# A change to a kernel

A Trainium2 kernel in raw Bass. Each change is traced through the code before it is run; then its result is given, and at the end why.

## The kernel

This version passes the check below. Parts that the changes do not touch are left out, as marked.

~~~python
import math
from contextlib import ExitStack
import concourse.bass as bass
from concourse import mybir
P = 128
F32 = mybir.dt.float32
I32 = mybir.dt.int32
U32 = mybir.dt.uint32
ALU = mybir.AluOpType
ACT = mybir.ActivationFunctionType
AX = mybir.AxisListType
EPS = 1e-5
GT = 4
# ... lines 14 to 60 stand in the diff
    NT = src.shape[1]
    NG = NT // GT
    DK = D // P
    NE, _, H = w1.shape
    HK = H // P
    R = D + 2
    NJ_ALL = (2 * NP + NE * (P - 1)) // P
    CAP = NP + P
# ... lines 69 to 78 stand in the diff
        return nc.values_load_multi_w_load_instructions(row, engines=[engine], min_val=0, max_val=most, **check)[1]
    unchecked = {"skip_runtime_bounds_check_because": "worked out on the chip from node numbers, within these bounds"}
    with ExitStack() as ctx:
        def sb(name, shape, dt=F32):
            return ctx.enter_context(nc.sbuf_tensor(name, shape, dt))
        def sem(name):
            return ctx.enter_context(nc.semaphore(name))
        bank = [ctx.enter_context(nc.psum_tensor(f"bank{i}", [P, 512], F32)) for i in range(8)]
        turned_b, hidden_b, result_b, sums_b, product_b, small_b = bank[2:8]
# ... lines 88 to 91 left out
        w1_of = [heap[:, behind + s * DK * H:behind + (s + 1) * DK * H].rearrange("p (k h) -> p k h", k=DK) for s in range(XW)]
        behind += XW * DK * H
        hid = [heap[:, behind + s * H:behind + (s + 1) * H].rearrange("p (k t) -> p k t", k=HK) for s in range(2)]
        assert behind + 2 * H <= NB * D
        agg = sb("agg", [P, NB + 1, D + 1])
        ring = sb("ring", [P, GS * GT, D + 1])
        onehot = sb("onehot", [P, GS, GT, P])
# ... lines 99 to 103 left out
        wr_sb = sb("wr_sb", [P, DK, NE])
        br_sb = sb("br_sb", [P, NE])
# ... lines 106 to 122 left out
        inside = sb("inside", [P, NT])
# ... lines 124 to 127 left out
        block_i = sb("block_i", [1, NG], I32)
# ... lines 129 to 141 left out
        rows = [sb(f"rows{s}", [P, 2, R]) for s in range(XP)]
        slot_i = [sb(f"slot_i{s}", [P, 2], I32) for s in range(XP)]
        sums_t = [sb(f"sums_t{s}", [P, 2 * DK, P]) for s in range(2)]
        normal_t = [sb(f"normal_t{s}", [P, DK, P]) for s in range(2)]
# ... lines 146 to 149 left out
        logits = [sb(f"logits{s}", [P, NE]) for s in range(2)]
# ... lines 151 to 169 left out
        list_f = sb("list_f", [1, 2, NJ_ALL])
        list_i = sb("list_i", [1, NJ_ALL, 2], I32)
        end_i = sb("end_i", [1, NE], I32)
        spread = [sb(f"spread{c}", [P, NE]) for c in range(2)]
# ... lines 174 to 180 stand in the diff
        var_ready, root_ready, stats_ready, feat_ready = (sem(n) for n in ("var_ready", "root_ready", "stats_ready", "feat_ready"))
        table_out = sem("table_out")
        trash_out = sem("trash_out")
        base_ready, base_bc, miss_sum, miss_bc, miss_ready = (
            sem(n) for n in ("base_ready", "base_bc", "miss_sum", "miss_bc", "miss_ready"))
        chain = sem("chain")
        gathered = [sem(f"gathered{q}") for q in range(GS)]
        hot_ready, summed, added = (sem(n) for n in ("hot_ready", "summed", "added"))
# ... lines 189 to 191 left out
        class Pass:
            def __init__(self, name, planned):
                self.planned = planned
                def one(n):
                    return sem(f"{name}_{n}")
                def ring_of(n, depth):
                    return [sem(f"{name}_{n}{s}") for s in range(depth if planned else 1)]
                self.sums_set = one("sums_set")
                self.sums_turned = one("sums_turned")
                self.sums_copied = one("sums_copied")
                self.produced = one("produced")
                self.x1_set = one("x1_set")
                self.moments = one("moments")
                self.root = one("root")
                self.normal = one("normal")
                self.second = one("second")
                self.normal_turned = one("normal_turned")
                self.normal_copied = one("normal_copied")
# ... lines 210 to 214 left out
                self.acc_set = one("acc_set")
# ... lines 216 to 221 left out
                self.hidden = one("hidden")
                self.biased = one("biased")
                self.gelu = one("gelu")
                self.result = one("result")
# ... lines 226 to 230 left out
                self.c_choose = one("c_choose")
                self.c_place = one("c_place")
                self.c_list = one("c_list")
# ... lines 234 to 236 left out
                self.scattered = ring_of("scattered", XP)
                self.row_in = ring_of("row_in", XR)
                self.w1_in = ring_of("w1_in", XW)
            def slot(self, n, depth):
                return n % depth if self.planned else 0
            def use(self, n, depth):
                return n // depth + 1 if self.planned else n + 1
            def freed(self, n, depth):
                return max(n - depth + 1, 0) if self.planned else n
        main, again = Pass("p", True), Pass("r", False)
        d_hidden, d_biased, d_gelu, d_result, d_sum, d_share, d_out = (
            sem(n) for n in ("d_hidden", "d_biased", "d_gelu", "d_result", "d_sum", "d_share", "d_out"))
        LAST = NB - 1
# ... lines 250 to 261 stand in the diff
        @block.sync
        def _(sp):
            def hold(s, v):
                if isinstance(v, int) and v == 0:
                    return
                sp.wait_ge(s, v)
                if not isinstance(v, int):
                    sp.sem_inc(gate_sp, 1)
# ... lines 270 to 282 left out
            sp.dma_start(wr_sb[:, :, :], w_r.rearrange("(k p) n -> p k n", p=P)).then_inc(small_in, 16)
            sp.dma_start(br_sb[:, :], b_r.broadcast_to([P, NE])).then_inc(small_in, 16)
# ... lines 285 to 288 left out
            sp.dma_start(rows_tab[NE * CAP:NE * CAP + P, :], empty_row[:, :]).then_inc(trash_out, 16)
            sp.wait_ge(table_out, 16 * LC_N)
            def load_nodes(S, n, b):
                s = S.slot(n, XF)
                hold(S.normal, S.freed(n, XF))
# ... lines 294 to 296 left out
            def store_x1(S, n, b):
                s = S.slot(n, XF)
                hold(S.x1_set, n + 1)
                sp.dma_start(nodes(out, b), xf[s][:, :]).then_inc(S.x1_out[s], 16)
            def all_placed(S, n):
                if S.planned:
                    for m in range(max(n - XP + 1, 0), n + 1):
                        sp.wait_ge(S.scattered[m % XP], 32 * (m // XP + 1))
                else:
                    sp.wait_ge(S.scattered[0], 32 * (n + 1))
            def close_lists(S, n_lists):
                sp.wait_ge(S.listed, n_lists)
                for e0 in range(0, NE, 4):
                    ends = load_values(mybir.EngineType.SP, end_i[0:1, e0:e0 + 4], NE * CAP - P, **unchecked)
                    for end in ends:
                        sp.dma_start(rows_tab[bass.ds(end, P), :], empty_row[:, :]).then_inc(S.ends_out, 16)
                sp.wait_ge(S.ends_out, 16 * NE)
            def load_w1(e):
                w = (NJ + e) % XW
                hold(main.hidden, min(NJ + e - XW + 1, NJ))
# ... lines 317 to 329 stand in the diff
            for k in range(HK):
                sp.dma_start(w2_sb[:, k, :, :], w2[:, k * P:(k + 1) * P, :].rearrange("e p d -> p e d")).then_inc(w2_in, 16)
            sp.dma_start(b1_sb[:, :, :], b1).then_inc(b_in, 16)
# ... lines 333 to 344 stand in the diff
                        if c == len(lists) - 1:
# ... lines 346 to 352 stand in the diff
            sp.dma_start(nodes(out, 0), xf[LAST % XF][:, :]).then_inc(d_out, 16)
            sp.wait_ge(trash_out, 32)
            sp.wait_ge(d_out, 16)
            n_miss = sp.value_load(missed_i[0:1, 0:1], min_val=0, max_val=2 * NT * P)
            with sp.If(n_miss > 0):
                sp.wait_ge(edges_done, 1)
                load_nodes(again, 0, 0)
                store_x1(again, 0, 0)
                with sp.Fori(1, NB) as n:
                    load_nodes(again, n, n)
# ... lines 363 to 371 stand in the diff
                if isinstance(v, int) and v == 0:
                    return
                pool.wait_ge(s, v)
                if not isinstance(v, int):
                    pool.sem_inc(gate_pool, 1)
# ... lines 377 to 381 left out
            pool.iota(caps[:, :], [[CAP, NE + 1]], base=0, channel_multiplier=0, **precise).then_inc(consts, 1)
# ... lines 383 to 401 left out
            def gather(t):
                g, q = NG - 1 - t, t % GS
                if t >= GS:
                    pool.wait_ge(summed, t - GS + 1)
                for i in range(GT):
                    k = g * GT + i
                    pool.indirect_dma_start(ring[:, q * GT + i, 0:D], None, table,
                                            bass.IndirectOffsetOnAxis(src_sb[:, k:k + 1], 0)).then_inc(gathered[q], 16)
            def scatter_rows(S, n):
                s = S.slot(n, XP)
                hold(S.second, n + 1)
                hold(S.rows_set, n + 1)
                for c in range(2):
                    pool.indirect_dma_start(rows_tab, bass.IndirectOffsetOnAxis(slot_i[s][:, c:c + 1], 0),
                                            rows[s][:, c, :], None).then_inc(S.scattered[s], 16)
            def x1_stored(S, n):
                if S.planned:
# ... lines 419 to 422 left out
            def add_rows(S, j):
                hold(S.y_added, 16 * j)
                hold(S.y_set, j + 1)
                pool.indirect_dma_start(out, bass.IndirectOffsetOnAxis(row[S.slot(j, XR)][:, D + 1:R].bitcast(I32), 0),
                                        y_out[S.slot(j, XY)][:, :], None, compute_op=ALU.add).then_inc(S.y_added, 16)
            pool.wait_ge(src_in, 16)
            pool.wait_ge(table_out, 16 * LC_N)
            pool.wait_ge(ring_ones, 1)
            seen = -1
# ... lines 432 to 441 stand in the diff
                        pool.wait_ge(trash_out, 32)
                    add_rows(main, j)
            pool.wait_ge(main.y_added, 16 * NJ)
            n_miss = pool.value_load(missed_i[0:1, 0:1], min_val=0, max_val=2 * NT * P)
            with pool.If(n_miss > 0):
                with pool.Fori(0, NT) as t:
                    pool.wait_ge(m_sum, NB * t + 1)
                    pool.tensor_copy(idx[:, 0:1], src_sb[:, bass.ds(t, 1)]).then_inc(m_idx, 1)
                    pool.wait_ge(m_idx, t + 1)
                    pool.sem_inc(gate_pool, 1)
                    pool.indirect_dma_start(ring[:, 0, 0:D], None, table,
                                            bass.IndirectOffsetOnAxis(idx[:, 0:1], 0)).then_inc(m_gathered, 16)
                scatter_rows(again, 0)
                with pool.Fori(1, NB) as n:
                    scatter_rows(again, n)
# ... lines 457 to 462 left out
        def _(act):
            def hold(s, v):
                if isinstance(v, int) and v == 0:
                    return
                act.wait_ge(s, v)
                if not isinstance(v, int):
                    act.sem_inc(gate_act, 1)
# ... lines 470 to 474 left out
            for c in range(LC_N):
                lo, hi = first_of[c], first_of[c + 1]
                act.wait_ge(stats_ready, c + 1)
                for b in range(lo, hi):
                    act.activation(xs[:, b, :], xs[:, b, :], ACT.Identity, bias=nmr[:, b:b + 1],
# ... lines 480 to 483 left out
            def copy_sums(S, n):
                hold(S.produced, S.freed(n, 2))
                hold(S.sums_turned, n + 1)
                act.copy(sums_t[S.slot(n, 2)][:, :, :], sums_b[:, :].rearrange("p (k t) -> p k t", k=2 * DK)).then_inc(S.sums_copied, 1)
            def root(S, n):
                s = S.slot(n, 2)
                hold(S.moments, n + 1)
                act.activation(nscale[s][:, :], nmv[s][:, 1:2], ACT.Sqrt, bias=eps_2[:, 0:1], scale=1.0 + EPS).then_inc(S.root, 1)
            def second_row(S, n):
                s = S.slot(n, XP)
                hold(S.normal, n + 1)
                act.copy(rows[s][:, 1, 0:D], rows[s][:, 0, 0:D]).then_inc(S.second, 1)
            def copy_normal(S, n):
                hold(S.routed, S.freed(n, 2))
                hold(S.normal_turned, n + 1)
# ... lines 499 to 505 stand in the diff
                s = S.slot(n, 2)
                hold(S.lead_set, n + 1)
                act.activation(share[s][:, :], lead[s][:, :], ACT.Tanh, scale=0.5).then_inc(S.shared, 1)
            def copy_row(S, j):
                s = S.slot(j, 2)
                hold(S.hidden, S.freed(j, 2))
                hold(S.row_turned, j + 1)
                for k in range(DK):
                    last = act.activation(row_t[s][:, k, :], turned_b[:, k * P:(k + 1) * P], ACT.Identity,
                                          bias=gb_sb[:, 1, k:k + 1], scale=gb_sb[:, 0, k:k + 1])
                last.then_inc(S.row_copied, 1)
            def gelu(S, j):
                s = S.slot(j, 2)
                hold(S.biased, j + 1)
                act.activation(hid[s], hid[s], ACT.Gelu).then_inc(S.gelu, 1)
            def dense_gelu(e):
# ... lines 522 to 543 stand in the diff
                def finish_again(n):
                    copy_sums(again, n)
                    root(again, n)
                    second_row(again, n)
                    copy_normal(again, n)
                    shares(again, n)
                def tile_again(j):
                    copy_row(again, j)
                    gelu(again, j)
# ... lines 553 to 559 left out
        def _(pe):
            def hold(s, v):
                if isinstance(v, int) and v == 0:
                    return
                pe.wait_ge(s, v)
                if not isinstance(v, int):
                    pe.sem_inc(gate_pe, 1)
# ... lines 567 to 569 left out
            pe.matmul(product_b[:, 0:NG], ones[0:1, :], base_f, start=True, stop=True).then_inc(base_bc, 1)
            pe.wait_ge(miss_sum, 1)
            pe.matmul(small_b[0:1, 0:1], n_missed[:, 0:1], ones[:, 0:1], start=True, stop=True).then_inc(miss_bc, 1)
            pe.wait_ge(ring_ones, 1)
            def turn(to, rows_of):
                for k in range(DK):
                    last = pe.transpose(to[:, k * P:(k + 1) * P], rows_of[:, k * P:(k + 1) * P], ident[:, :])
                return last
            def group(t):
                q = t % GS
                pe.wait_ge(hot_ready, t + 1)
                pe.wait_ge(gathered[q], 16 * GT * (t // GS + 1))
                if t >= 2:
                    pe.wait_ge(added, t - 1)
                for i in range(GT):
# ... lines 585 to 596 stand in the diff
                    turn(sums_b[:, 0:D], sums_again)
                turn(sums_b[:, D:2 * D], ff[s]).then_inc(S.sums_turned, 1)
            def product(S, n):
# ... lines 600 to 605 stand in the diff
                    pe.matmul(product_b[:, D:2 * D], t[:, k, :], wn_sb[:, k, :], start=(k == 0), stop=(k == DK - 1))
                for k in range(DK):
                    pe.matmul(product_b[:, 0:D], t[:, DK + k, :], ws_sb[:, k, :], start=(k == 0), stop=False)
# ... lines 609 to 632 stand in the diff
                hold(S.row_copied, S.freed(j, 1))
                turn(turned_b, row[S.slot(j, XR)]).then_inc(S.row_turned, 1)
            def hidden(S, j):
                w = S.slot(j, XW)
                hold(S.row_copied, j + 1)
                hold(S.w1_in[w], 16 * DK * S.use(j, XW))
                hold(S.biased, S.freed(j, 1))
                for c in range(HK):
                    for k in range(DK):
                        last = pe.matmul(hidden_b[:, c * P:(c + 1) * P], w1_of[w][:, k, c * P:(c + 1) * P],
                                         row_t[S.slot(j, 2)][:, k, :], start=(k == 0), stop=(k == DK - 1))
                last.then_inc(S.hidden, 1)
            def results(S, j):
                s = S.slot(j, 2)
                hold(S.gelu, j + 1)
                hold(S.c_y, S.freed(j, 1))
                e, = load_values(mybir.EngineType.PE, list_i[0:1, bass.ds(j, 1), 0], NE - 1, **unchecked)
                for k in range(HK):
                    last = pe.matmul(result_b[:, 0:D], hid[s][:, k, :],
                                     w2_sb[:, k, bass.ds(e, 1), :].rearrange("p o d -> p (o d)"), start=(k == 0), stop=(k == HK - 1))
                last.then_inc(S.result, 1)
            dense_hidden_b, dense_result_b = (hidden_b, bank[0]), (result_b, bank[1])
            def dense_hidden(e):
                w = (NJ + e) % XW
                if e == 0:
                    pe.wait_ge(main.normal_copied, NB)
                    pe.wait_ge(main.biased, NJ)
                pe.wait_ge(main.w1_in[w], 16 * DK * ((NJ + e) // XW + 1))
                if e >= 2:
                    pe.wait_ge(d_biased, e - 1)
                for c in range(HK):
                    for k in range(DK):
                        last = pe.matmul(dense_hidden_b[e % 2][:, c * P:(c + 1) * P], w1_of[w][:, k, c * P:(c + 1) * P],
                                         normal_t[LAST % 2][:, k, :], start=(k == 0), stop=(k == DK - 1))
                last.then_inc(d_hidden, 1)
            def dense_result(e):
                pe.wait_ge(d_gelu, e + 1)
                if e == 0:
                    pe.wait_ge(main.c_y, NJ)
                if e >= 2:
                    pe.wait_ge(d_sum, 2 * (e - 1))
                for k in range(HK):
                    last = pe.matmul(dense_result_b[e % 2][:, 0:D], hid[e % 2][:, k, :], w2_sb[:, k, e, :],
# ... lines 676 to 706 stand in the diff
            n_miss = pe.value_load(missed_i[0:1, 0:1], min_val=0, max_val=2 * NT * P)
            with pe.If(n_miss > 0):
                with pe.Fori(0, NT) as t:
                    pe.wait_ge(m_gathered, 16 * (t + 1))
# ... lines 711 to 717 left out
                def finish_again(n):
                    turn_sums(again, n, n)
                    product(again, n)
                    turn_normal(again, n)
                    router(again, n)
                    place(again, n)
                def tile_again(j):
                    turn_row(again, j)
                    hidden(again, j)
# ... lines 727 to 730 left out
                count(again, 0, NB - 1)
# ... lines 732 to 736 left out
        def _(dve):
            def hold(s, v):
                if isinstance(v, int) and v == 0:
                    return
                dve.wait_ge(s, v)
                if not isinstance(v, int):
                    dve.sem_inc(gate_dve, 1)
# ... lines 744 to 748 left out
            def linker(s, first, count):
                done = [0]
                def after(ins):
                    done[0] += 1
                    assert done[0] <= count
                    ins.then_inc(s, 1)
                    hold(s, first + done[0])
# ... lines 756 to 759 left out
            def moments_of(c):
                lo, hi = first_of[c], first_of[c + 1]
                dve.wait_ge(x_in[c], 16)
                for b in range(lo, hi):
                    last = dve.bn_stats(stats[:, b, :], xs[:, b, :])
                link(last)
                for b in range(lo, hi):
                    last = dve.bn_aggr(mv[:, b, :], stats[:, b, :])
# ... lines 768 to 798 left out
            link(dve.tensor_tensor(down[:, 1:NG], base_i[0:1, 1:NG], base_i[0:1, 0:NG - 1], ALU.is_lt))
            link(dve.tensor_reduce(fine[:, 0:1], down, AX.X, ALU.add))
            link(dve.tensor_tensor(n_missed[0:1, 0:1], n_missed[0:1, 0:1], fine[:, 0:1], ALU.add))
            link(dve.tensor_scalar(block_i[:, :], base_i[0:1, :], 7, None, ALU.arith_shift_right))
            for n in range(NB - 1):
                f, g = NB - 1 - n, NG - 1 - done_at[n]
                last = dve.tensor_copy(claim[:, f - 1:f], block_i[:, g:g + 1])
            link(last)
# ... lines 807 to 813 left out
            dve.tensor_copy(missed_i[:, :], small_b[0:1, 0:1]).then_inc(miss_ready, 1)
            dve.wait_ge(agg_zero, NB + 1)
            def one_hots(t):
                g, q = NG - 1 - t, t % GS
                if t >= GS:
                    dve.wait_ge(summed, t - GS + 1)
# ... lines 820 to 822 left out
            def add_sums(t, blk):
                g = NG - 1 - t
                dve.wait_ge(summed, t + 1)
                if t:
                    dve.wait_ge(added, t)
                for n, mask in ((0, in_first), (1, in_second)):
                    a = agg[:, bass.ds(blk + n, 1), :].rearrange("p o d -> p (o d)")
                    last = dve.scalar_tensor_tensor(out=a, in0=bank[t % 2][:, 0:D + 1], scalar=mask[:, g:g + 1],
                                                    in1=a, op0=ALU.mult, op1=ALU.add)
                last.then_inc(added, 1)
            def degrees(S, n, b):
# ... lines 834 to 840 stand in the diff
                after(dve.reciprocal(ninv[s][:, :], ninv[s][:, :]))
            def x1_sums(S, n):
                s, s2 = S.slot(n, XF), S.slot(n, 2)
                after = linker(S.c_sum, 2 * n, 2)
                hold(S.produced, n + 1)
                after(dve.scalar_tensor_tensor(out=xf[s][:, :], in0=product_b[:, D:2 * D], scalar=ninv[s2][:, 0:1], in1=xf[s][:, :],
                                               op0=ALU.mult, op1=ALU.add))
                dve.tensor_tensor(xf[s][:, :], xf[s][:, :], product_b[:, 0:D], ALU.add).then_inc(S.x1_set, 1)
                hold(S.x1_set, n + 1)
                after(dve.bn_stats(nstats[s2][:, :], xf[s][:, :]))
                dve.bn_aggr(nmv[s2][:, :], nstats[s2][:, :]).then_inc(S.moments, 1)
            def normal(S, n):
                s, s2, p = S.slot(n, XF), S.slot(n, 2), S.slot(n, XP)
                after = linker(S.c_scale, n, 1)
                hold(S.root, n + 1)
                after(dve.reciprocal(nscale[s2][:, :], nscale[s2][:, :]))
                hold(S.scattered[p], 32 * (S.use(n, XP) - 1))
                dve.tensor_scalar(rows[p][:, 0, 0:D], xf[s][:, :], nmv[s2][:, 0:1], nscale[s2][:, 0:1],
                                  ALU.subtract, ALU.mult).then_inc(S.normal, 1)
            def choose(S, n):
                s = S.slot(n, 2)
                after = linker(S.c_choose, 5 * n, 5)
# ... lines 863 to 869 stand in the diff
                after(dve.tensor_copy(top_f[s][:, :], top_i[s][:, 0:2]))
                after(dve.tensor_tensor(choice[s][:, :, :], iota[:, 0:NE].unsqueeze(1).broadcast_to([P, 2, NE]),
                                        top_f[s][:, :].unsqueeze(2).broadcast_to([P, 2, NE]), ALU.is_equal))
                dve.tensor_tensor(both[s][:, :], choice[s][:, 0, :], choice[s][:, 1, :], ALU.add).then_inc(S.chosen, 1)
            def slots(S, n, b):
                s, s2 = S.slot(n, XP), S.slot(n, 2)
                after = linker(S.c_place, 3 * n, 3)
                hold(S.placed, n + 1)
                after(dve.tensor_tensor(places[:, :], small_b[:, D + 16:D + 16 + NE], caps[:, 0:NE], ALU.add))
                after(dve.tensor_tensor(chosen_place[:, :, :], choice[s2][:, :, :],
                                        places[:, :].unsqueeze(1).broadcast_to([P, 2, NE]), ALU.mult))
                dve.tensor_tensor(placed_so_far[:, :], placed_so_far[:, :], both[s2][:, :], ALU.add).then_inc(S.acc_set, 1)
                after(dve.tensor_reduce(slot_f[:, :], chosen_place[:, :, :], AX.X, ALU.add))
                dve.tensor_copy(slot_i[s][:, :], slot_f[:, :])
                dve.tensor_copy(rows[s][:, :, D + 1].bitcast(I32), node_i[:, bass.ds(b, 1)].broadcast_to([P, 2]))
                hold(S.shared, n + 1)
                dve.scalar_tensor_tensor(out=rows[s][:, :, D], in0=signs[:, :], scalar=share[s2][:, 0:1], in1=half[:, :],
                                         op0=ALU.mult, op1=ALU.add).then_inc(S.rows_set, 1)
            def hand_out(S, c, first, upto_n, whole):
                k = upto_n - first
                after = linker(S.c_list, 12 * c, 12)
                dve.wait_ge(S.counted, c + 1)
                counts = small_b[0:1, D + 32:D + 32 + NE]
                if whole:
                    dve.tensor_tensor(end_i[:, :], counts, caps[0:1, 0:NE], ALU.add)
                    after(dve.tensor_scalar(full_i[:, :], counts, float(P - 1), None, ALU.add))
                else:
                    after(dve.tensor_copy(full_i[:, :], counts))
                after(dve.tensor_scalar(full_i[:, :], full_i[:, :], 7, None, ALU.arith_shift_right))
                after(dve.tensor_tensor(fresh[:, :], full_i[:, :], handed[:, :], ALU.subtract))
                after(dve.tensor_tensor_scan(upto[:, 1:], ones[0:1, 0:NE], fresh[:, :], 0.0, ALU.mult, ALU.add))
                after(dve.tensor_scalar(upto[:, 1:], upto[:, 1:], float(k), None, ALU.min))
                after(dve.tensor_tensor(fresh[:, :], handed[:, :], upto[:, 0:NE], ALU.subtract))
                dve.tensor_tensor(handed[:, :], fresh[:, :], upto[:, 1:], ALU.add)
                dve.tensor_copy(tile_0[:, NE:], caps[0:1, NE:])
                after(dve.scalar_tensor_tensor(out=tile_0[:, 0:NE], in0=fresh[:, :], scalar=float(P), in1=caps[0:1, 0:NE],
# ... lines 906 to 915 left out
                dve.tensor_scalar(list_i[:, first:upto_n, 1], list_f[:, 1, 0:k], float(NE * CAP), None, ALU.min).then_inc(S.listed, 1)
# ... lines 917 to 924 left out
            def weighted(S, j, e):
                y = y_out[S.slot(j, XY)]
                after = linker(S.c_y, j, 1)
                hold(S.y_added, 16 * S.freed(j, XY))
                hold(S.result, j + 1)
                after(dve.tensor_tensor(y[:, :], result_b[:, 0:D], b2_sb[:, bass.ds(e, 1), :].rearrange("p o d -> p (o d)"),
                                        ALU.add))
                dve.tensor_scalar(y[:, :], y[:, :], row[S.slot(j, XR)][:, D:D + 1], None, ALU.mult).then_inc(S.y_set, 1)
            dense_hidden_b, dense_result_b = (hidden_b, bank[0]), (result_b, bank[1])
            def dense_shares():
                s = LAST % 2
                dve.wait_ge(main.chosen, NB)
                dve.wait_ge(main.shared, NB)
                after = linker(d_share, 0, 3)
                after(dve.scalar_tensor_tensor(out=two_shares[:, :], in0=signs[:, :], scalar=share[s][:, 0:1], in1=half[:, :],
                                               op0=ALU.mult, op1=ALU.add))
                after(dve.tensor_scalar(spread[0][:, :], choice[s][:, 0, :], two_shares[:, 0:1], None, ALU.mult))
                after(dve.scalar_tensor_tensor(out=spread[1][:, :], in0=choice[s][:, 1, :], scalar=two_shares[:, 1:2],
                                               in1=spread[0][:, :], op0=ALU.mult, op1=ALU.add))
            def dense_bias(e):
                if e == 0:
                    dve.wait_ge(main.result, NJ)
# ... lines 947 to 951 left out
            def dense_sum(e):
                y = xf[LAST % XF][:, :]
# ... lines 954 to 957 left out
                dve.wait_ge(d_sum, 2 * e + 1)
                dve.wait_ge(d_result, e + 1)
                dve.scalar_tensor_tensor(out=y, in0=dense_result_b[e % 2][:, 0:D], scalar=spread[1][:, e:e + 1], in1=y,
# ... lines 961 to 989 stand in the diff
                    if e == 0:
# ... lines 991 to 1003 stand in the diff
                dve.wait_ge(main.y_added, 16 * NJ)
                with dve.Fori(0, NT) as t:
                    with dve.Fori(0, NB) as w:
                        dve.wait_ge(m_sum, NB * t + w + 1)
                        dve.tensor_scalar(onehot[:, 0, 0, :], iota[:, :], missed[:, bass.ds(t, 1)], None,
                                          ALU.is_equal).then_inc(m_hot, 1)
                        dve.wait_ge(m_hot, NB * t + w + 1)
                        m = missed[:, bass.ds(t, 1)]
                        dve.tensor_scalar(m, m, float(-P), None, ALU.add)
                        dve.wait_ge(m_sum, NB * t + w + 2)
                        a = agg[:, bass.ds(w, 1), :].rearrange("p o d -> p (o d)")
# ... lines 1015 to 1019 left out
                def finish_again(n):
                    degrees(again, n, n)
                    x1_sums(again, n)
                    normal(again, n)
                    choose(again, n)
                    slots(again, n, n)
# ... lines 1026 to 1069 left out
~~~

## The check

Each version is built for the chip and then run in the instruction-level simulator with its race detector on. The run must end, and the outputs must be finite and agree with the reference within bounds. A version can fail by a data race, a semaphore race, a deadlock, NaN or inf, wrong values, a read of memory that it has not written, or a refusal by the build. The simulator fills memory that was never written with NaN and refuses most reads of bytes that still belong to an earlier tile.

## Change 1, to the kernel above

~~~diff
--- before.py
+++ after.py
@@ -14,47 +14,62 @@
 GS = 4
 LC = 7
 CHUNKS = (3, *[LC] * 6, 4)
-AHEAD = 4
+AHEAD = 5
 XF = 3
-XP = 5
-XR = 9
+XP = 6
+XR = 10
 XW = 3
 XY = 6
-SCATTER_AT = 11
-ADD_AT = 8
-LATE_SCATTER_AT = 7
-LATE_ADD_AT = 5
 CONSTS = 17
 FIRST_LIST = 4
 LIST_STEP = 4
 FINISH_GAP = 3.45
 TILE_GAP = 1.75
+BLOCK_STEPS = {"turn": (0, 0), "copy": (1, 0), "product": (2, 1), "x1": (3, 1), "root": (3, 1), "normal": (4, 2),
+               "store": (4, 2), "second": (5, 2), "turn_normal": (5, 3), "copy_normal": (6, 3), "router": (7, 4),
+               "choose": (8, 4), "shares": (8, 4), "place": (9, 5), "slots": (10, 5), "count": (11, 6), "list": (12, 6),
+               "scatter": (13, 7)}
+TILE_STEPS = {"turn": (0, 0), "copy": (1, 0), "hidden": (2, 1), "bias": (3, 1), "gelu": (3, 1), "result": (4, 2),
+              "weigh": (5, 2), "add": (9, 5)}
 def plan(NB, NG, NE):
     done_at = []
     for n in range(NB - 1):
         g = int((NG * GT * P * math.sqrt((NB - 1 - n) / NB) - 1024) // (GT * P))
         done_at.append(NG - 1 - max(g, 0))
     done_at.append(NG - 1)
-    finish, scatter = [], []
-    for n in range(NB - 1):
-        finish.append(max(done_at[n] + 1, AHEAD + math.ceil(FINISH_GAP * n), finish[-1] + 3 if finish else 0))
-        scatter.append(finish[n] + (SCATTER_AT if n < NB - 4 else LATE_SCATTER_AT))
-    finish.append(NG)
+    late = NB - 3
+    block_at = {step: [] for step in BLOCK_STEPS}
+    for n in range(NB):
+        if n == NB - 1:
+            first = NG + 1
+        else:
+            first = max(done_at[n] + 2, AHEAD + math.ceil(FINISH_GAP * n), block_at["turn"][-1] + 3 if n else 0)
+        if n >= late:
+            first = max(first, *(block_at[step][-1] - at[1] for step, at in BLOCK_STEPS.items()))
+            if n == late:
+                first = max(first, block_at["choose"][-1] + 1 - BLOCK_STEPS["product"][1])
+        for step, at in BLOCK_STEPS.items():
+            block_at[step].append(first + at[n >= late])
     lists = []
     for n in [*range(FIRST_LIST, NB - 3, LIST_STEP), NB - 3]:
         lists.append((n, 2 * (n + 1) - (NE - 1)))
     lists.append((NB - 2, 2 * (NB - 1) + NE * (P - 1) // P))
-    begin, add, list_of = [], [], []
+    begin, tight, list_of = [], [], []
     at = 0.0
     for c, (n, upto) in enumerate(lists):
-        ready = scatter[n] + 2
-        late = c >= len(lists) - 3
+        ready = max(block_at["scatter"][n], block_at["list"][n]) + 2
         for j in range(len(begin), upto):
-            at = max(at + (1.0 if late else TILE_GAP), ready)
+            tight.append(c >= len(lists) - 3)
+            if tight[-1]:
+                gap = 1.0 if len(tight) > 1 and tight[-2] else TILE_STEPS["bias"][0] + 1 - TILE_STEPS["hidden"][1]
+            at = max(at + (gap if tight[-1] else TILE_GAP), ready)
             begin.append(math.ceil(at))
-            add.append(max(begin[-1] + (LATE_ADD_AT if late else ADD_AT), add[-1] if add else 0))
             list_of.append(c)
-    return done_at, finish, scatter, lists, begin, add, list_of
+    tile_at = {}
+    for step, off in TILE_STEPS.items():
+        tile_at[step] = [begin[j] + off[tight[j]] for j in range(len(begin))]
+    tile_at["add"] = [max(tile_at["add"][:j + 1]) for j in range(len(begin))]
+    return done_at, block_at, lists, tile_at, list_of
 def build(nc, x, src, dst, w_self, w_neigh, b_gnn, gamma, beta, w_r, b_r, w1, b1, w2, b2, out):
     NP, D = x.shape
     NB = NP // P
@@ -69,10 +84,10 @@
     first_of = [sum(CHUNKS[:c]) for c in range(len(CHUNKS) + 1)]
     LC_N = len(CHUNKS)
     assert first_of[-1] == NB and NG % GS == 0 and NJ_ALL <= P and DK == 2 and NE == 8
-    done_at, finish, scatter, lists, begin, add, list_of = plan(NB, NG, NE)
-    NJ = len(begin)
-    DENSE = NG + 4
-    END = max(add[-1] + 1, DENSE + NE + 1)
+    done_at, block_at, lists, tile_at, list_of = plan(NB, NG, NE)
+    NJ = len(list_of)
+    DENSE = max(block_at["router"][NB - 1], tile_at["hidden"][-1] + 1)
+    END = max(tile_at["add"][-1] + 1, DENSE + NE + 1)
     table = nc.dram_tensor("feature_table", [NP, D], F32, kind="Internal").ap()
     rows_tab = nc.dram_tensor("expert_rows", [NE * CAP + P, R], F32, kind="Internal").ap()
     def load_values(engine, row, most, **check):
@@ -174,7 +189,8 @@
         two_shares = sb("two_shares", [P, 2])
         row = [sb(f"row{s}", [P, R]) for s in range(XR)]
         row_t = [sb(f"row_t{s}", [P, DK, P]) for s in range(2)]
-        y_out = [sb(f"y_out{s}", [P, D]) for s in range(XY)]
+        in_scratch = NT // D
+        y_out = [inside[:, s * D:(s + 1) * D] for s in range(in_scratch)] + [sb(f"y_out{s}", [P, D]) for s in range(in_scratch, XY)]
         small_in, dst_in, src_in, w2_in, b_in = (sem(n) for n in ("small_in", "dst_in", "src_in", "w2_in", "b_in"))
         x_in = [sem(f"x_in{c}") for c in range(LC_N)]
         consts, agg_zero, ring_ones = (sem(n) for n in ("consts", "agg_zero", "ring_ones"))
@@ -250,12 +266,12 @@
         block = ctx.enter_context(nc.Block())
         def nodes(t, b):
             return t[bass.ds(b * P, P), :]
-        def in_slot(t):
-            return [j for j in range(NJ) if begin[j] == t]
-        def stage_in(t, k):
-            return [n for n in range(NB) if finish[n] + k == t]
-        def routed_in(t, k):
-            return [n for n in stage_in(t, k) if n < LAST]
+        def blocks_in(t, step, ahead=0):
+            return [n for n in range(NB) if block_at[step][n] - ahead == t]
+        def routed_in(t, step):
+            return [n for n in blocks_in(t, step) if n < LAST]
+        def tiles_in(t, step, ahead=0):
+            return [j for j in range(NJ) if tile_at[step][j] - ahead == t]
         def dense_in(t):
             return [e for e in range(NE) if DENSE + e == t]
         list_at = {n: c for c, (n, upto_n) in enumerate(lists)}
@@ -317,13 +333,15 @@
                 hold(d_hidden, max(e - XW + 1, 0))
                 for k in range(DK):
                     sp.dma_start(w1_of[w][:, k, :], w1[e, k * P:(k + 1) * P, :]).then_inc(main.w1_in[w], 16)
-            def load_tile(S, j):
-                s, w = S.slot(j, XR), S.slot(j, XW)
+            def load_rows(S, j):
+                s = S.slot(j, XR)
                 hold(S.y_added, 16 * S.freed(j, XR))
+                at, = load_values(mybir.EngineType.SP, list_i[0:1, bass.ds(j, 1), 1], NE * CAP, **unchecked)
+                sp.dma_start(row[s][:, :], rows_tab[bass.ds(at, P), :]).then_inc(S.row_in[s], 16)
+            def load_w1_of(S, j):
+                w = S.slot(j, XW)
                 hold(S.hidden, S.freed(j, XW))
                 e, = load_values(mybir.EngineType.SP, list_i[0:1, bass.ds(j, 1), 0], NE - 1, **unchecked)
-                at, = load_values(mybir.EngineType.SP, list_i[0:1, bass.ds(j, 1), 1], NE * CAP, **unchecked)
-                sp.dma_start(row[s][:, :], rows_tab[bass.ds(at, P), :]).then_inc(S.row_in[s], 16)
                 for k in range(DK):
                     sp.dma_start(w1_of[w][:, k, :], w1[bass.ds(e, 1), k * P:(k + 1) * P, :].rearrange("o p h -> p (o h)")).then_inc(S.w1_in[w], 16)
             load_nodes(main, 0, NB - 1)
@@ -333,12 +351,14 @@
             sp.dma_start(b2_sb[:, :, :], b2.broadcast_to([P, NE * D]).rearrange("p (e d) -> p e d", e=NE)).then_inc(b_in, 16)
             seen = -1
             for t in range(END):
-                for n in routed_in(t, 2):
+                for n in routed_in(t, "store"):
                     store_x1(main, n, NB - 1 - n)
-                for n in stage_in(t, -2):
+                for n in blocks_in(t, "turn", 2):
                     if n:
                         load_nodes(main, n, NB - 1 - n)
-                for j in in_slot(t + 2):
+                for j in tiles_in(t, "hidden", 2):
+                    load_w1_of(main, j)
+                for j in tiles_in(t, "turn", 2):
                     c = list_of[j]
                     if c > seen:
                         all_placed(main, lists[c][0])
@@ -346,7 +366,7 @@
                             close_lists(main, c + 1)
                         sp.wait_ge(main.listed, c + 1)
                         seen = c
-                    load_tile(main, j)
+                    load_rows(main, j)
             for e in range(NE):
                 load_w1(e)
             sp.wait_ge(d_sum, 2 * NE)
@@ -363,9 +383,11 @@
                     store_x1(again, n, n)
                 all_placed(again, NB - 1)
                 close_lists(again, 1)
-                load_tile(again, 0)
+                load_rows(again, 0)
+                load_w1_of(again, 0)
                 with sp.Fori(1, NJ_ALL) as j:
-                    load_tile(again, j)
+                    load_rows(again, j)
+                    load_w1_of(again, j)
         @block.gpsimd
         def _(pool):
             def hold(s, v):
@@ -432,10 +454,9 @@
             for t in range(END):
                 if t < NG:
                     gather(t)
-                for n in range(LAST):
-                    if scatter[n] == t:
-                        scatter_rows(main, n)
-                for j in [j for j in range(NJ) if add[j] == t]:
+                for n in routed_in(t, "scatter"):
+                    scatter_rows(main, n)
+                for j in tiles_in(t, "add"):
                     if list_of[j] > seen:
                         seen = list_of[j]
                         x1_stored(main, lists[seen][0])
@@ -499,7 +520,7 @@
                 if S.planned and n == 0:
                     act.wait_ge(small_in, 16 * 7)
                 for k in range(DK):
-                    last = act.activation(normal_t[S.slot(n, 2)][:, k, :], small_b[:, k * P:(k + 1) * P], ACT.Identity,
+                    last = act.activation(normal_t[S.slot(n, 2)][:, k, :], sums_b[:, k * P:(k + 1) * P], ACT.Identity,
                                           bias=gb_sb[:, 1, k:k + 1], scale=gb_sb[:, 0, k:k + 1])
                 last.then_inc(S.normal_copied, 1)
             def shares(S, n):
@@ -522,22 +543,22 @@
                 act.wait_ge(d_biased, e + 1)
                 act.activation(hid[e % 2], hid[e % 2], ACT.Gelu).then_inc(d_gelu, 1)
             for t in range(END):
-                for j in in_slot(t):
+                for n in blocks_in(t, "copy"):
+                    copy_sums(main, n)
+                for j in tiles_in(t, "copy"):
                     copy_row(main, j)
-                for j in in_slot(t - 1):
+                for j in tiles_in(t, "gelu"):
                     gelu(main, j)
-                for n in stage_in(t, 3):
+                for n in blocks_in(t, "copy_normal"):
                     copy_normal(main, n)
-                for n in stage_in(t, 4):
+                for n in blocks_in(t, "shares"):
                     shares(main, n)
                 for e in dense_in(t):
                     dense_gelu(e)
-                for n in stage_in(t, 1):
+                for n in blocks_in(t, "root"):
                     root(main, n)
-                for n in routed_in(t, 2):
+                for n in routed_in(t, "second"):
                     second_row(main, n)
-                for n in stage_in(t, 0):
-                    copy_sums(main, n)
             n_miss = act.value_load(missed_i[0:1, 0:1], min_val=0, max_val=2 * NT * P)
             with act.If(n_miss > 0):
                 act.wait_ge(edges_done, 1)
@@ -585,12 +606,15 @@
                     last = pe.matmul(bank[t % 2][:, 0:D + 1], onehot[:, q, i, :], ring[:, q * GT + i, :],
                                      start=(i == 0), stop=(i == GT - 1))
                 last.then_inc(summed, 1)
+            issued = {"sums": 0, "normal": 0, "product": 0, "router": 0, "count": 0}
             def turn_sums(S, n, b):
                 s = S.slot(n, XF)
+                hold(S.normal_copied, issued["normal"] if S.planned else n)
+                issued["sums"] += 1
                 hold(S.node_in[s], 32 * S.use(n, XF))
                 hold(S.sums_copied, S.freed(n, 1))
                 if S.planned:
-                    pe.wait_ge(added, finish[n])
+                    pe.wait_ge(added, max(done_at[n] + 1, block_at["turn"][n] - 1))
                     turn(sums_b[:, 0:D], agg[:, b, 0:D])
                 else:
                     hold(S.sums_set, n + 1)
@@ -600,6 +624,8 @@
                 t = sums_t[S.slot(n, 2)]
                 hold(S.sums_copied, n + 1)
                 hold(S.x1_set, S.freed(n, 1))
+                hold(S.c_choose, max(5 * issued["router"] - 4, 0) if S.planned else 5 * n)
+                issued["product"] += 1
                 if S.planned and n == 0:
                     pe.wait_ge(small_in, 16 * 7)
                 for k in range(DK):
@@ -609,24 +635,29 @@
                 pe.matmul(product_b[:, 0:D], ones[0:1, :], bg_sb[:, :], start=False, stop=True).then_inc(S.produced, 1)
             def turn_normal(S, n):
                 hold(S.normal, n + 1)
-                hold(S.acc_set, S.freed(n, 1))
-                if S.planned and n - 1 in list_at:
-                    pe.wait_ge(S.c_list, 12 * list_at[n - 1] + 1)
-                turn(small_b, rows[S.slot(n, XP)][:, 0, :]).then_inc(S.normal_turned, 1)
+                hold(S.sums_copied, issued["sums"] if S.planned else n + 1)
+                issued["normal"] += 1
+                turn(sums_b, rows[S.slot(n, XP)][:, 0, :]).then_inc(S.normal_turned, 1)
             def router(S, n):
                 hold(S.normal_copied, n + 1)
+                hold(S.x1_set, issued["product"] if S.planned else n + 1)
+                issued["router"] += 1
                 for k in range(DK):
-                    last = pe.matmul(small_b[:, D:D + NE], normal_t[S.slot(n, 2)][:, k, :], wr_sb[:, k, :],
+                    last = pe.matmul(product_b[:, 0:NE], normal_t[S.slot(n, 2)][:, k, :], wr_sb[:, k, :],
                                      start=(k == 0), stop=(k == DK - 1))
                 last.then_inc(S.routed, 1)
             def place(S, n):
                 hold(S.chosen, n + 1)
+                hold(S.acc_set, S.freed(n, 1))
+                if S.planned:
+                    hold(S.c_list, max(12 * issued["count"] - 11, 0))
                 pe.matmul(small_b[:, D + 16:D + 16 + NE], upper[:, :], both[S.slot(n, 2)][:, :], start=True, stop=False)
                 pe.matmul(small_b[:, D + 16:D + 16 + NE], ones[:, :], placed_so_far[:, :], start=False, stop=True).then_inc(S.placed, 1)
             def count(S, c, n):
                 pe.wait_ge(S.acc_set, n + 1)
                 if c:
                     pe.wait_ge(S.listed, c)
+                issued["count"] += 1
                 pe.matmul(small_b[0:1, D + 32:D + 32 + NE], ones[:, 0:1], placed_so_far[:, :], start=True, stop=True).then_inc(S.counted, 1)
             def turn_row(S, j):
                 hold(S.row_in[S.slot(j, XR)], 16 * S.use(j, XR))
@@ -676,31 +707,31 @@
                                      start=(k == 0), stop=(k == HK - 1))
                 last.then_inc(d_result, 1)
             for t in range(END):
-                for j in in_slot(t):
+                for n in blocks_in(t, "turn"):
+                    turn_sums(main, n, NB - 1 - n)
+                for j in tiles_in(t, "turn"):
                     turn_row(main, j)
-                for j in in_slot(t - 1):
+                for j in tiles_in(t, "hidden"):
                     hidden(main, j)
-                for n in stage_in(t, 6):
+                for n in blocks_in(t, "count"):
                     if n in list_at:
                         count(main, list_at[n], n)
-                for n in routed_in(t, 5):
+                for n in routed_in(t, "place"):
                     place(main, n)
-                for n in stage_in(t, 4):
+                for n in blocks_in(t, "router"):
                     router(main, n)
                 for e in dense_in(t):
                     dense_hidden(e)
                 for e in dense_in(t - 1):
                     dense_result(e)
-                for n in stage_in(t, 3):
+                for n in blocks_in(t, "turn_normal"):
                     turn_normal(main, n)
-                for n in stage_in(t, 1):
+                for n in blocks_in(t, "product"):
                     product(main, n)
-                for j in in_slot(t - 2):
+                for j in tiles_in(t, "result"):
                     if j == 0:
                         pe.wait_ge(w2_in, 16 * HK)
                     results(main, j)
-                for n in stage_in(t, 0):
-                    turn_sums(main, n, NB - 1 - n)
                 if t < NG:
                     group(t)
             pe.wait_ge(miss_ready, 1)
@@ -834,7 +865,7 @@
                 s = S.slot(n, 2)
                 after = linker(S.c_degree, 2 * n, 2)
                 if S.planned:
-                    dve.wait_ge(added, min(finish[n] + 1, NG))
+                    dve.wait_ge(added, min(block_at["turn"][n], NG))
                 else:
                     dve.tensor_copy(sums_again, agg[:, bass.ds(b, 1), 0:D].rearrange("p o d -> p (o d)")).then_inc(S.sums_set, 1)
                 after(dve.tensor_scalar(ninv[s][:, :], agg[:, bass.ds(b, 1), D], 1.0, None, ALU.max))
@@ -863,7 +894,7 @@
                 hold(S.routed, n + 1)
                 if S.planned and n == 0:
                     dve.wait_ge(small_in, 16 * 7)
-                after(dve.tensor_tensor(logits[s][:, :], small_b[:, D:D + NE], br_sb[:, :], ALU.add))
+                after(dve.tensor_tensor(logits[s][:, :], product_b[:, 0:NE], br_sb[:, :], ALU.add))
                 after(dve.max(top[s][:, :], logits[s][:, :]))
                 dve.tensor_tensor(lead[s][:, :], top[s][:, 0:1], top[s][:, 1:2], ALU.subtract).then_inc(S.lead_set, 1)
                 after(dve.max_index(top_i[s][:, :], top[s][:, :], logits[s][:, :]))
@@ -961,29 +992,31 @@
                                          op0=ALU.mult, op1=ALU.add).then_inc(d_sum, 1)
             one_hots(0)
             one_hots(1)
-            of_tile = {}
+            of_tile, window_of = {}, {}
             for t in range(END):
                 if t < NG:
                     if t % GS == 0:
                         g = NG - 1 - t
-                        blocks = load_values(mybir.EngineType.DVE, block_i[0:1, g - GS + 1:g + 1], NB - 1, **unchecked)
+                        windows = load_values(mybir.EngineType.DVE, block_i[0:1, g - GS + 1:g + 1], NB - 1, **unchecked)
+                        for i in range(GS):
+                            window_of[t + i] = windows[GS - 1 - i]
                     if t + 2 < NG:
                         one_hots(t + 2)
-                for n in stage_in(t, 2):
+                for n in blocks_in(t, "normal"):
                     normal(main, n)
-                for j in in_slot(t - 1):
+                for j in tiles_in(t, "bias"):
                     if j == 0:
                         dve.wait_ge(b_in, 32)
                     dve.wait_ge(main.listed, list_of[j] + 1)
                     of_tile[j] = expert(j)
                     hidden_bias(main, j, of_tile[j])
-                for n in stage_in(t, 6):
+                for n in blocks_in(t, "list"):
                     if n in list_at:
                         c = list_at[n]
                         hand_out(main, c, lists[c - 1][1] if c else 0, lists[c][1], c == len(lists) - 1)
-                for n in routed_in(t, 5):
+                for n in routed_in(t, "slots"):
                     slots(main, n, NB - 1 - n)
-                for n in stage_in(t, 4):
+                for n in blocks_in(t, "choose"):
                     choose(main, n)
                 for e in dense_in(t):
                     dense_bias(e)
@@ -991,13 +1024,14 @@
                         dense_shares()
                 for e in dense_in(t - 1):
                     dense_sum(e)
-                for n in stage_in(t, 1):
+                for n in blocks_in(t, "x1"):
                     x1_sums(main, n)
-                for j in in_slot(t - 2):
+                for j in tiles_in(t, "weigh"):
                     weighted(main, j, of_tile.pop(j))
-                if t < NG:
-                    add_sums(t, blocks[GS - 1 - t % GS])
-                for n in stage_in(t, 0):
+                if 1 <= t <= NG:
+                    hold(main.sums_turned, len([n for n in range(LAST) if block_at["turn"][n] <= t]))
+                    add_sums(t - 1, window_of.pop(t - 1))
+                for n in blocks_in(t, "turn"):
                     degrees(main, n, NB - 1 - n)
             n_miss = dve.value_load(missed_i[0:1, 0:1], min_val=0, max_val=2 * NT * P)
             with dve.If(n_miss > 0):
~~~

### Trace

1. Hunks in order.
 - Constants: XP 5→6, XR 9→10. `plan` returns `block_at` and `tile_at`, with early and late offsets.
 - `DENSE` and `END` are derived from the plan.
 - `y_out` slots below `NT // D` become slices of `inside`.
 - SP: `load_tile` is split into `load_rows` and `load_w1_of`.
 - Pool: scatters and adds follow the plan.
 - ACT: `copy_normal` reads `sums_b`; the loop is reordered.
 - PE: `turn_normal` writes `sums_b`, `router` writes `product_b[:, 0:NE]`, and new holds use `issued`.
 - DVE: `choose` reads `product_b`; `add_sums(t - 1)` runs one step later behind a `sums_turned` hold; `window_of` replaces `blocks`.

2. Sizes. CHUNKS sums to 49, so NB=49, LAST=48, late=46. NT is not printed; with NG=196 (NT=784) as a trial, block 0 has done_at=4 and first=max(6,5)=6. Then block 1 is at 9, block 2 at 12, block 3 at 16, with gaps of 3 or 4. At the end: block 44 at 157, block 45 at 161. Block 46 gets choose[45]=169, so 169; block 47 gets 172; LAST gets 197.

3. Does `sums_b` get overwritten before ACT reads it? Early: turn at f, copy f+1, turn_normal f+5, copy_normal f+6. `turn_normal` holds `sums_copied` at `issued["sums"]`; `turn_sums` holds `normal_copied` at `issued["normal"]`. These cover alternating writers.
 Two `turn_normal` calls with no turn between them do occur: block 44 at 162 and block 45 at 166, since turn 46 is at 169. `turn_normal(45)` itself has no hold on `normal_copied`. However `router(44)` at 164, earlier on the PE queue, holds `normal_copied` ≥ 45. The PE waits there, so the write at 166 follows the read.

4. Is `product_b` safe with three uses? `router` holds `x1_set` at `issued["product"]`, so both halves have been read. `product` holds `c_choose` at 5·issued−4; choose n makes 5n+1 on the logits add, its only read of the bank, and 5(n+1)−4 = 5n+1. Correct.
 Routers 44 (164) and 45 (168) have no product between them (45 is at 163, 46 at 170). `place(44)` at 166 holds `chosen` ≥ 45, after choose 44, so it orders router 45. Each router starts its group with `start=(k == 0)`, which the Trainium skill's PSUM page says clears the bits; the products before it are already complete.

5. `small_b` now holds places and counts. `place(n)` holds `acc_set` ≥ n; `acc_set` comes after the linked read of the places. It also holds `c_list` ≥ 12·issued−11, the first link of the newest `hand_out`, a link on a read of counts. For the whole list, the last list (block 47), no place follows because `routed_in` drops LAST. Count early at f+11 precedes the next place at f+12 or later; late, count 46 is at 175 and place 47 at 177. `placed_so_far` is updated only after `placed`, which follows the count in PE order.

6. Does `turn_sums` race `agg`? It waits for `added` ≥ max(done_at+1, turn−1). DVE at step t performs `add_sums(t - 1)`, giving added=t, so t−1 is met after DVE step t−1. The next add, at step t, holds `sums_turned` at the number of turns with step ≤ t. Block 0: turn at 6 waits added 5; DVE step 6 waits sums_turned 1. LAST turns at 197 waiting for added 196, reached at step 196. `degrees` waits min(turn,NG), which DVE has just met. `group(t)` needs added ≥ t−1, made at step t−1. No cycle.

7. Do same-step waits close a cycle? Step 172: PE `turn_sums(47)` needs normal_copied 46, done at 167. ACT then runs `copy_sums(47)`, and `turn_normal(46)` needs sums_copied 48. ACT takes copy before copy_normal, which agrees.
 Step 173: PE router 46, then product 47, which waits for choose 46; DVE puts choose before x1. Early, a product may share a step with the choose it needs; DVE work ahead of that choose needs only PE steps up to t−1. Late steps that share t follow PE order: hidden, count, place, router, turn_normal, product, result. DVE needs bias after hidden, list after count, slots after place, choose after router, x1 after product, weigh after result. Consistent.

8. Tiles. Spacing early is 1 or 2. `hidden(j)` waits for bias j−1, at worst the same step, and that bias needs hidden j−1. At the seam the gap is 3+1−1=3, so hidden goes b+2 then b+4, bias b+3 then b+4. Weigh meets at b+5 for both tiles, run in ascending j, and the second result waits for `c_y` from the first weigh. `add` is made monotonic.

9. SP. `load_rows(j)` runs at begin−2, `load_w1_of(j)` at begin or begin−1, so `listed` is awaited before either register load. w1 slots: hold on hidden j−3, whose step is at most hidden_j−3. Rows ring: add j−10 comes before load j at the seam too (add b+9 against load b+10). `ready` is the later of scatter and list, plus 2, so `all_placed` is met by Pool at or before that step.

10. Dense tail. The trial plan gives 103 tiles, last begin 199, hidden 200, DENSE=201=router of LAST. `dense_bias(0)` waits for results NJ, issued by PE in the same step after `dense_hidden(0)` with no need of DVE's dense work. `dense_result(0)` at 202 waits for `c_y` NJ, weighed at 201. Banks 0 and 1 are free because added reached NG.

11. Slots: `rows` 6 with `scattered[n % 6]`; `all_placed` covers the last six blocks and older ones are covered by DVE's slot waits. `window_of` pops index t−1 up to NG−1, each filled before; at a reload the old values were live in the old code too.

12. `y_out` over `inside`: who still reads `inside`? Its uses are in omitted lines. The printed loop and miss path use `in_first`, `in_second` and `missed`, never `inside`. `y_out` is first written in `weighted`, after the DVE prologue. No printed reader conflicts.

13. Space: `rows` +2064, `slot_i` +8, `row` +1032, `y_out` −3·1024 in the trial; the bare sizes net +32 bytes per partition. The total cannot be formed. Two semaphores are added.

14. Repeat pass: `product` holds 5·n, `router` x1_set n+1, `turn_normal` sums_copied n+1, `turn_sums` normal_copied n, `place` acc_set n. Trace-time `issued` is not used there as a value.

15. No fault follows from the printed lines. The riskiest new access is `turn_normal` into `sums_b`, closed by the `sums_copied` hold together with the router's `normal_copied` wait. What remains uncertain is the hidden use of `inside` and the space total. The forecast is that it passes.

Verdict before the run: it passes the check (chance of passing: 79 in 100).

### Result

The version passed the check.

## Why change 1 passed

A near version failed with a data race:

~~~text
RaceCondition: Single-core race (core 0)
READ(agg) without proper synchronization with prior op WRITE(agg) which is DVE instruction #2046, but this READ is only synchronized with DVE instructions through #2043.
[cut]
~~~

From that version to this one (the hunks that bear on the fault; 7 others are left out):

~~~diff
--- before.py
+++ after.py
@@ -614,5 +615,5 @@
                 hold(S.sums_copied, S.freed(n, 1))
                 if S.planned:
-                    pe.wait_ge(added, done_at[n] + 1)
+                    pe.wait_ge(added, max(done_at[n] + 1, block_at["turn"][n] - 1))
                     turn(sums_b[:, 0:D], agg[:, b, 0:D])
                 else:
@@ -865,5 +866,5 @@
                 after = linker(S.c_degree, 2 * n, 2)
                 if S.planned:
-                    dve.wait_ge(added, done_at[n] + 1)
+                    dve.wait_ge(added, min(block_at["turn"][n], NG))
                 else:
                     dve.tensor_copy(sums_again, agg[:, bass.ds(b, 1), 0:D].rearrange("p o d -> p (o d)")).then_inc(S.sums_set, 1)
@@ -1029,4 +1030,5 @@
                     weighted(main, j, of_tile.pop(j))
                 if 1 <= t <= NG:
+                    hold(main.sums_turned, len([n for n in range(LAST) if block_at["turn"][n] <= t]))
                     add_sums(t - 1, window_of.pop(t - 1))
                 for n in blocks_in(t, "turn"):
~~~

The likeliest place to break was `agg`: DVE adds to run-time windows while PE turns finished blocks out of it. The near version's message says a read of `agg` was ordered only through DVE #2043 while #2046 had also written it. There both readers, `turn_sums` on PE and `degrees` on DVE, waited only for `added` at `done_at[n] + 1`. The message does not say which one it means, and its instruction numbers do not settle it.

With a trial NG of 196, block 3 has done_at 10 and turn step 16. The near wait was met at 11, while later adds were already issued. The plan only predicts that they no longer bring edges of that block; `add_sums` still writes both `blk` and `blk + 1` each time, and the window index is a run-time value.

The passing lines are `pe.wait_ge(added, max(done_at[n] + 1, block_at["turn"][n] - 1))`, here 15, and `dve.wait_ge(added, min(block_at["turn"][n], NG))`, here 16. They order the read after every add issued before it. `hold(main.sums_turned, ...)` keeps the next add behind the PE read; that half alone was not run.

The rule is in the code and message: every earlier write of the part of `agg` that is read must be ordered before the read. The Trainium skill's architecture overview says engines run independently and need semaphores.

On a chip. No chip run of this version is shown, and a pass in the simulator leaves that open.

The trace in hindsight. Step 6 decided it: it closed both directions on `agg`, though step 15 ranked `sums_b` as riskier.

Step 8, "Spacing early is 1 or 2", is false: the trial plan begins tile 2 at 38 and tile 3 at 48. Step 10, "last begin 199, hidden 200, DENSE=201", is false: the recount gives 203, 204 and 205, so DENSE comes from the last hidden tile, not the router. Its 202 for `dense_result(0)` and 201 for the last weigh become 206 and 205; the order it argues still holds. Step 11, "the old values were live in the old code too", is false: the old set was last used at t % GS == 3, before the reload; now one value outlives it.

Steps 2 to 7, 10 and 13 use a trial NT. Step 12 rested on left-out uses of `inside`, step 13 on an unformed total; the pass settles both for the simulator and build.

To carry over. When a planned reader shares a buffer with run-time-indexed adds, check that its wait covers every add issued before it, not only those the plan expects to matter, and that the next add waits for the read.
